# A change to a kernel

A Trainium2 kernel in raw Bass. Each change is traced through the code before it is run; then its result is given, and at the end why.

## The inputs

From the reference program:

~~~python
kernel_name = 'mk_decoder_preln_d1_seqx_r4_e0f460'
~~~

The reference program's inputs, by name, type and shape:

~~~text
x: float32 [16, 256, 512]
ctx_2048: float32 [16, 256, 512]
L0_attn_q_w: float32 [512, 512]
L0_attn_q_b: float32 [512]
L0_attn_k_w: float32 [512, 512]
L0_attn_k_b: float32 [512]
L0_attn_v_w: float32 [512, 512]
L0_attn_v_b: float32 [512]
L0_attn_o_w: float32 [512, 512]
L0_attn_o_b: float32 [512]
L0_xattn_ssm_kernel: float32 [32, 512]
L0_xattn_D: float32 [32]
L0_ffn_w_gate_up: float32 [2816, 512]
L0_ffn_w_down: float32 [512, 1408]
~~~

## The kernel

This version passes the check below. Parts that the changes do not touch are left out, as marked.

~~~python
from contextlib import ExitStack
import concourse.bass as bass
from concourse import mybir
F32 = mybir.dt.float32
F32R = mybir.dt.float32r
F16 = mybir.dt.float16
BF16 = mybir.dt.bfloat16
ALU = mybir.AluOpType
ACT = mybir.ActivationFunctionType
AX_X = mybir.AxisListType.X
P = 128
B, S, D = 16, 256, 512
TT, DT = S // P, D // P
H, HD = 16, 32
HPT = P // HD
# ... lines 16 to 18 left out
VW = HD + 1
VP = HD + 2
NH, HJ = 32, 8
LT = D // P
HB = 8
PAIRS = HJ * (HJ + 1) // 2
WRAP = HJ + HJ // 2
I_FF = 1408
CH = [(0, 512), (512, 512), (1024, 384)]
IT = I_FF // P
QMAX, EPS_Q = 127.0, 1e-8
MAGIC = 1.5 * 2.0 ** 23
def reached(eng, sem, value):
    if not isinstance(value, int) or value > 0:
        eng.wait_ge(sem, value)
def alone(eng, sem):
    eng.wait_ge(sem, 1)
# ... lines 36 to 59 left out
    x1d = nc.dram_tensor("x_after_attention", (B, S, D), F32, kind="Internal").ap()
    with ExitStack() as top:
        eye_f = top.enter_context(nc.sbuf_tensor("eye_f", [P, P], F32))
        eye_b = top.enter_context(nc.sbuf_tensor("eye_b", [P, P], BF16))
# ... lines 64 to 67 left out
def attention(nc, ctx, x, wqT, wkT, wvT, woT, bq, bk, bv, bo, eye, mask, x1d, eye_f, eye_b):
    sb = lambda n, s, d: ctx.enter_context(nc.sbuf_tensor(n, s, d))
    ps = lambda n, s, d: ctx.enter_context(nc.psum_tensor(n, s, d))
    sem = lambda n: ctx.enter_context(nc.semaphore(n))
# ... lines 72 to 170 left out
    with nc.Block() as block:
# ... lines 172 to 255 left out
        def _(pe):
# ... lines 257 to 266 left out
            def job(i, p, n, k, jobs, step, bank, x_done):
# ... lines 268 to 270 left out
                if name == "X":
                    pe.wait_ge(xn_done, (i + off) * TT + m + 1)
                    for t in range(DT):
                        mm = nc.tensor.transpose(bank[:, t * P:(t + 1) * P], x_n[:, m, t * P:(t + 1) * P], eye_f[:])
                    mm.then_inc(g_full, 1)
                if name == "A":
                    pe.wait_ge(attb_done, (i + off + 1) * HPT)
                    for t in range(DT):
                        mm = nc.tensor.transpose(bank[:, t * P:(t + 1) * P], att[1 - p][:, m, t * P:(t + 1) * P], eye_f[:])
                    mm.then_inc(g_full, 1)
                if name == "QK":
# ... lines 282 to 285 left out
                    for w, side in both:
                        mm = split3(bank[:, side * S:(side + 1) * S],
# ... lines 288 to 291 left out
                if name == "V":
                    q = (p + off) % 2
                    mm = split3(bank[:], lambda t: (xT_hi[q][:, t, m * P:(m + 1) * P], xT_lo[q][:, t, m * P:(m + 1) * P]),
# ... lines 295 to 297 left out
                if name == "O":
# ... lines 299 to 301 left out
                    mm = split3(bank[:], lambda t: (aT_hi[:, m, t, :], aT_lo[:, m, t, :]),
# ... lines 303 to 305 left out
            def scores(hn, h, p):
                reached(pe, exp_done, hn - 1)
                bank, (t, j) = s_ps[h % 2], divmod(h, HPT)
                for q0, w, at in ((0, P, 0), (P, S, P)):
                    nc.tensor.matmul(bank[:, at:at + w], q_st[p][:, j, t, q0:q0 + P], k_st[p][:, j, t, 0:w],
                                     start=True, stop=False)
                    mm = nc.tensor.matmul(bank[:, at + w - P:at + w], eye_b[:], mask_b[:], start=False, stop=True)
                mm.then_inc(s_full, 1)
            def turn(hn, h):
                pe.wait_ge(exp_done, hn + 1)
                reached(pe, plo_done, hn - 1)
                for c in range(3):
                    mm = nc.tensor.transpose(t_ps[h % 2][:, c * P:(c + 1) * P], prob[h % 2][:, c * P:(c + 1) * P], eye_f[:])
                mm.then_inc(t_full, 1)
            def values(hn, h, gn, p):
# ... lines 321 to 324 left out
                for q, tiles in ((0, ((0, 0),)), (1, ((0, 1), (1, 2)))):
                    dst = bank[:, (q * HPT + h % HPT) * VW:(q * HPT + h % HPT + 1) * VW]
                    for kt, c in tiles:
# ... lines 328 to 331 left out
                        mm = nc.tensor.matmul(dst, pl, v_hi[p][:, kt, h, 0:VW], start=False, stop=last)
# ... lines 333 to 369 left out
        def _(act):
# ... lines 371 to 388 left out
            def exps(hn, h):
                act.wait_ge(max_done, hn + 1)
                reached(act, t_full, hn - 1)
                for t, (at, w) in enumerate(((0, P), (P, S))):
                    ins = nc.scalar.activation(prob[h % 2][:, at:at + w], s_ps[h % 2][:, at:at + w], ACT.Exp,
                                               bias=negmax[:, h % 2, t:t + 1])
# ... lines 395 to 425 left out
        def _(dve):
# ... lines 427 to 451 left out
            def row_stats(i):
                dve.wait_ge(x_loaded, 16 * (i + 1))
                for t in range(TT):
                    ins = nc.vector.bn_stats(stats[:, t, :], x_in[:, t, :])
                ins.then_inc(raw_stats, 1)
                alone(dve, raw_stats)
                dve.wait_ge(raw_stats, i + 1)
                for t in range(TT):
                    ins = nc.vector.bn_aggr(mv[:, t, :], stats[:, t, :])
                ins.then_inc(stats_done, 1)
            def normalise(i, after):
                dve.wait_ge(rstd_done, i + 1)
                reached(dve, g_full, after)
                for t in range(TT):
                    nc.vector.tensor_scalar(x_n[:, t, :], x_in[:, t, :], mv[:, t, 0:1], rstd[:, t:t + 1],
                                            ALU.subtract, ALU.mult).then_inc(xn_done, 1)
# ... lines 468 to 473 left out
            def prob_low(hn, h):
                dve.wait_ge(phi_done, hn + 1)
                nc.vector.tensor_tensor(pT_lo[h % 2][:], t_ps[h % 2][:, 0:PCOL], pT_hi[h % 2][:],
                                        ALU.subtract).then_inc(plo_done, 1)
            def divide(gn, g, p):
                dve.wait_ge(pv_done, (gn + 1) * HPT)
                o = o_ps[:, 0:TT * HPT * VW].rearrange("p (t h c) -> p t h c", t=TT, h=HPT)
                nc.vector.reciprocal(rsum[:, g % 2], o[:, :, :, HD]).then_inc(rsum_done, 1)
# ... lines 482 to 526 left out
            for k, j in enumerate(JOBS_END):
                low(B, 0, n0 + k, j, g_ps[(n0 + k) % G], h0 + his(JOBS_END, k))
def mixer(nc, ctx, x1d, ctxr, kerpad, dvec, w1, w2, anti, out, eye_f, eye_b):
    sb = lambda n, s, d: ctx.enter_context(nc.sbuf_tensor(n, s, d))
    ps = lambda n, s, d: ctx.enter_context(nc.psum_tensor(n, s, d))
    sem = lambda n: ctx.enter_context(nc.semaphore(n))
    OT1, OT2 = w1.shape[0] // P, w2.shape[0] // P
    w1T = sb("w1T", [P, DT, 2 * I_FF], BF16)
    w2T = sb("w2T", [P, IT, D], BF16)
    s1_b = sb("s1_b", [P, 2 * I_FF], F32)
    s2_b = sb("s2_b", [P, D], F32)
# ... lines 538 to 549 stand in the diff
    x_q = sb("x_q", [P, D], F32)
    qT = [sb(f"qT{p}", [P, LT, 2, WRAP * HB], F32) for p in range(2)]
    prod = [sb(f"prod{p}", [P, 2, HJ * HJ * HB], F32) for p in range(2)]
    tree4 = sb("tree4", [P, 2, 4 * HJ * HB], F32)
    tree2 = sb("tree2", [P, 2, 2 * HJ * HB], F32)
# ... lines 555 to 566 stand in the diff
    up = sb("up", [P, I_FF], F32)
    hid = sb("hid", [P, I_FF], F32)
# ... lines 569 to 577 stand in the diff
    f_ps = [ps(f"f_ps{p}", [P, 512], F32) for p in range(2)]
# ... lines 579 to 585 stand in the diff
    y_full, prod_done = sem("y_full"), sem("prod_done")
# ... lines 587 to 596 stand in the diff
        for r in range(4):
            body(r, r % 2)
# ... lines 599 to 605 stand in the diff
        @block.sync
# ... lines 607 to 618 stand in the diff
                sp.dma_start(toep[p][:], kerpad[bass.ds(h, 1)].rearrange("h p f -> p (h f)")).then_inc(toep_loaded[p], 16)
            def load_res(h):
                alone(sp, started)
                reached(sp, x2_done, h)
                for half in range(2):
                    sp.dma_start(x_r[half * 64:half * 64 + 64, :], tokens(x1d, h, half)).then_inc(res_in, 16)
# ... lines 625 to 643 stand in the diff
        def _(pe):
            def conv(h, p, lt):
                if lt == 0:
                    pe.wait_ge(kv_done, h + 1)
                    pe.wait_ge(toep_done, h + 1)
                reached(pe, prod_done, h * LT + lt - 1)
                for half in range(2):
                    for mt in range(lt + 1):
                        mm = nc.tensor.matmul(y_ps[lt % 2][:, half, 0:PAIRS * HB], toep[p][:, (lt - mt) * P:(lt - mt + 1) * P],
                                              kv[p][:, 2 * mt + half, :], start=mt == 0, stop=mt == lt)
                mm.then_inc(y_full, 1)
            def queries(h):
                pe.wait_ge(xq_done, h + 1)
                reached(pe, x2_done, h - 1)
                for t in range(LT):
                    mm = nc.tensor.transpose(a_ps[:, t * P:(t + 1) * P], x_q[:, t * P:(t + 1) * P], eye_f[:])
                mm.then_inc(qt_full, 1)
            def mixed(h, p):
                pe.wait_ge(yT_done, (h + 1) * LT)
                reached(pe, down_done, h - 1)
                pe.wait_ge(qt_done, h + 2 if not (isinstance(h, int) and h == NH - 1) else NH)
                for t in range(LT):
# ... lines 666 to 740 stand in the diff
                q = a_ps[:].rearrange("p (t a c) -> p t a c", t=LT, a=2)
                for a in range(2):
                    nc.scalar.copy(qT[p][:, :, a, 0:64], q[:, :, a])
                    ins = nc.scalar.copy(qT[p][:, :, a, 64:96], q[:, :, a, 0:32])
                ins.then_inc(qt_done, 1)
            def tokens_out(h):
# ... lines 747 to 768 stand in the diff
            def inv_std(done, h, mv, var, var_done, rstd, rstd_done):
                pool.wait_ge(done, h + 1)
                nc.gpsimd.tensor_tensor(var[:], mv[:, 1:2], eps2[:], ALU.add).then_inc(var_done, 1)
                pool.wait_ge(var_done, h + 1)
                nc.gpsimd.tensor_tensor(rstd[:], var[:], half_neg2[:], ALU.pow).then_inc(rstd_done, 1)
            def tree(h, p, lt):
                n, w = h * LT + lt + 1, HJ * HB
                pool.wait_ge(prod_done, n)
                pr = prod[lt % 2]
                nc.gpsimd.tensor_tensor(tree4[:], pr[:, :, 0:4 * w], pr[:, :, 4 * w:8 * w], ALU.add).then_inc(t4_done, 1)
                pool.wait_ge(t4_done, n)
                nc.gpsimd.tensor_tensor(tree2[:], tree4[:, :, 0:2 * w], tree4[:, :, 2 * w:4 * w], ALU.add).then_inc(t2_done, 1)
                pool.wait_ge(t2_done, n)
                if lt == 0:
                    reached(pool, yt_full, h - 1)
                nc.gpsimd.tensor_tensor(yT[p][:, lt, :].rearrange("p (a c) -> p a c", a=2), tree2[:, :, 0:w],
                                        tree2[:, :, w:2 * w], ALU.add).then_inc(yT_done, 1)
            def outs(h, p):
# ... lines 787 to 832 stand in the diff
                                               in1=toep[p][:, 0:P], op0=ALU.mult, op1=ALU.add).then_inc(toep_done, 1)
            def shifted(tile, n, d0, nd):
                w = HJ * HB
                ap = tile[:, :, None, 0:w].broadcast_to([P, n, nd, w])
# ... lines 837 to 846 stand in the diff
                    dve.wait_ge(qt_done, h + 1)
                reached(dve, t4_done, h * LT + lt - 1)
                w = HJ * HB
                y, q, o = y_ps[lt % 2], qT[p][:, lt], prod[lt % 2]
                y4 = y[:, :, 0:4 * w].rearrange("p a (d c) -> p a d c", d=4)
                o_slots = o[:].rearrange("p a (s b) -> p a s b", b=HB)
                nc.vector.tensor_tensor(o[:, :, 0:4 * w].rearrange("p a (d c) -> p a d c", d=4), y4,
                                        shifted(q, 2, 0, 4), ALU.mult)
                ap = o[:, :, 0:3 * w].rearrange("p a (d c) -> p a d c", d=3)
                dims = [list(a) for a in ap.ap]
                dims[2][0] = 9 * HB
                nc.vector.tensor_tensor(bass.AP(ap.tensor, ap.offset + 33 * HB, dims), y4[:, :, 1:4, :],
                                        q[:, :, None, 0:w].broadcast_to([P, 2, 3, w]), ALU.mult)
                y5 = y[:, :, 4 * w:4 * w + w // 2]
# ... lines 861 to 877 stand in the diff
                reached(dve, out_done, h - 1)
# ... lines 879 to 938 stand in the diff
        sem = lambda n: ctx.enter_context(nc.semaphore(n))
        n_all = OT1 + OT2
        raw1 = sb("raw1", [P, OT1, D], F32)
        raw2 = sb("raw2", [P, OT2, I_FF], F32)
        rows = [sb(f"rows{p}", [P, I_FF], F32) for p in range(2)]
        ints = [sb(f"ints{p}", [P, I_FF], BF16) for p in range(2)]
        ones = sb("ones", [P, P], F32)
        diag = [sb(f"diag{p}", [P, P], F32) for p in range(2)]
        wmax, scale, inv = (sb(n, [P, n_all], F32) for n in ("wmax", "scale", "inv"))
        turn_ps = [ps(f"turn_ps{p}", [P, 1024], BF16) for p in range(4)]
        sc_ps = [ps(f"sc_ps{p}", [P, 512], F32) for p in range(2)]
# ... lines 950 to 952 left out
        diag_done, spread, spread_out = sem("diag_done"), sem("spread"), sem("spread_out")
# ... lines 954 to 958 left out
        raw = lambda n: raw1[:, n, :] if n < OT1 else raw2[:, n - OT1, :]
        with nc.Block() as block:
            @block.sync
            def _(sp):
                for g in range(G1):
                    sp.dma_start(raw1[:, g * per:(g + 1) * per], w1[g * per * P:(g + 1) * per * P].rearrange("(t p) d -> p t d", p=P)).then_inc(loaded1, 16)
                    if g == 0:
                        sp.wait_ge(loaded1, 16)
                sp.dma_start(raw2[:], w2.rearrange("(t p) d -> p t d", p=P)).then_inc(loaded2, 16)
                sp.dma_start(anti_s[:], anti).then_inc(small, 16)
                sp.dma_start(d_b[:], dvec.broadcast_to([P, NH])).then_inc(small, 16)
                sp.wait_ge(small, 32)
# ... lines 971 to 976 stand in the diff
            def _(dve):
                groups = [(raw1[:, g * per:(g + 1) * per], g * per, per, loaded1, 16 * (g + 1)) for g in range(G1)]
                groups.append((raw2[:], OT1, OT2, loaded2, 16))
                def scales(k):
                    src, n0, n, s, v = groups[k]
                    cols = slice(n0, n0 + n)
                    dve.wait_ge(s, v)
                    nc.vector.tensor_reduce(wmax[:, cols], src, AX_X, ALU.max, apply_absolute_value=True).then_inc(max_done, 1)
                    dve.wait_ge(max_done, k + 1)
                    nc.vector.tensor_scalar(scale[:, cols], wmax[:, cols], 1.0 / QMAX, EPS_Q, ALU.mult, ALU.max).then_inc(scale_done, 1)
                    dve.wait_ge(scale_done, k + 1)
                    nc.vector.reciprocal(inv[:, cols], scale[:, cols]).then_inc(inv_done, 1)
                def take(k):
# ... lines 990 to 992 left out
                    dst = w1T[:, :, n * P:(n + 1) * P] if n < OT1 else w2T[:, b:b + nb, (n - OT1) * P:(n - OT1 + 1) * P]
                    nc.vector.tensor_copy(dst, src).then_inc(taken, 1)
                for n in range(n_all):
# ... lines 996 to 999 left out
                    nc.vector.tensor_scalar(ints[n % 2][:, 0:width(n)], rows[n % 2][:, 0:width(n)], MAGIC, None,
                                            ALU.subtract).then_inc(int_done, 1)
                    reached(dve, spread, n - 1)
                    nc.vector.tensor_scalar(diag[n % 2][:], eye_f[:], scale[:, n:n + 1], None, ALU.mult).then_inc(diag_done, 1)
                    if n > 0:
                        for k in range(first_piece[n - 1], first_piece[n]):
                            take(k)
                for k in range(first_piece[n_all - 1], len(pieces)):
                    take(k)
            @block.scalar
            def _(act):
# ... lines 1011 to 1017 stand in the diff
                    nc.scalar.activation(rows[n % 2][:, 0:width(n)], raw(n), ACT.Copy, bias=MAGIC,
                                         scale=inv[:, n:n + 1]).then_inc(row_done, 1)
                    if n > 0:
                        spread_copy(n - 1)
                spread_copy(n_all - 1)
            @block.tensor
            def _(pe):
                pe.wait_ge(ones_set, 1)
                for n in range(n_all):
                    pe.wait_ge(int_done, n + 1)
                    for k in range(first_piece[n], first_piece[n + 1]):
                        _, b, nb = pieces[k]
                        reached(pe, taken, k - 3)
                        for t in range(nb):
                            mm = nc.tensor.transpose(turn_ps[k % 4][:, t * P:(t + 1) * P], ints[n % 2][:, (b + t) * P:(b + t + 1) * P], eye_b[:])
                        mm.then_inc(turned, 1)
                    pe.wait_ge(diag_done, n + 1)
                    reached(pe, spread_out, n - 1)
                    nc.tensor.matmul(sc_ps[n % 2][:, 0:P], ones[:], diag[n % 2][:], start=True, stop=True).then_inc(spread, 1)
# ... lines 1037 to 1065 left out
~~~

## The check

Each version is built for the chip and then run in the instruction-level simulator with its race detector on. The run must end, and the outputs must be finite and agree with the reference within bounds. A version can fail by a data race, a semaphore race, a deadlock, NaN or inf, wrong values, a read of memory that it has not written, or a refusal by the build. The simulator fills memory that was never written with NaN and refuses most reads of bytes that still belong to an earlier tile. The race detector takes semaphore waits and drains, with what follows from them, as order. Queue order serves between TensorE's matmuls and transposes, except in the row-tile case below; on another engine it does not order a compute instruction's write after an earlier compute instruction's read, whatever the distance. It also counts as data races, when nothing orders them, two engines on one PSUM bank and 32-partition quadrant, reads included; two matmuls from different row tiles of one tiling mode into one bank and quadrant; and two Pool instructions in which different Q7 cores both read or both write the same 16 partitions, the cores being counted from each operand's start partition. A wait on an engine's compute instruction covers its earlier compute instructions. Most reads of SBUF or PSUM bytes last written under another tensor's name are refused, padding included.

## Change 1, to the kernel above

~~~diff
--- before.py
+++ after.py
@@ -538,12 +538,14 @@
     anti_s = sb("anti_s", [P, P], F32)
     d_b = sb("d_b", [P, NH], F32)
     half_neg2 = sb("half_neg2", [P, 1], F32)
+    minus_one = sb("minus_one", [P, 1], F32)
+    least = sb("least", [P, 1], F32)
     eps2 = sb("eps2", [P, 1], F32)
-    ffn_weights(nc, w1, w2, dvec, anti, w1T, w2T, s1_b, s2_b, anti_s, d_b, half_neg2, eps2, eye_f, eye_b, OT1, OT2)
+    ffn_weights(nc, w1, w2, dvec, anti, w1T, w2T, s1_b, s2_b, anti_s, d_b, half_neg2, minus_one, least, eps2, eye_f, eye_b, OT1, OT2)
     tokens = lambda t, h, half: t[half * HB:(half + 1) * HB, bass.ds(h * HJ, HJ), :].rearrange("b i d -> i b d")
-    x_ln = sb("x_ln", [P, D], F32)
+    x_ln = [sb(f"x_ln{p}", [P, D], F32) for p in range(2)]
     x_r = sb("x_r", [P, D], F32)
-    c_in = sb("c_in", [P, LT * 2, WRAP * HB], F32)
+    c_in = [sb(f"c_in{p}", [P, LT * 2, WRAP * HB], F32) for p in range(2)]
     toep = [sb(f"toep{p}", [P, D], F32) for p in range(2)]
     kv = [sb(f"kv{p}", [P, LT * 2, PAIRS * HB], F32) for p in range(2)]
     st2, mv2, var2, rstd2 = sb("st2", [P, 6], F32), sb("mv2", [P, 2], F32), sb("var2", [P, 1], F32), sb("rstd2", [P, 1], F32)
@@ -555,12 +557,12 @@
     yT = [sb(f"yT{p}", [P, LT, P], F32) for p in range(2)]
     x2 = [sb(f"x2_{p}", [P, D], F32) for p in range(2)]
     st3, mv3, var3, rstd3 = sb("st3", [P, 6], F32), sb("mv3", [P, 2], F32), sb("var3", [P, 1], F32), sb("rstd3", [P, 1], F32)
-    x_v = sb("x_v", [P, D], F32)
+    neg_mean = sb("neg_mean", [P, 1], F32)
+    x_c = sb("x_c", [P, D], F32)
     x_t = sb("x_t", [P, D], F32)
     x_i = sb("x_i", [P, D], BF16)
-    amax = sb("amax", [P, 1], F32)
+    amax, vmax, v_rec, x_mul = (sb(n, [P, 1], F32) for n in ("amax", "vmax", "v_rec", "x_mul"))
     sx = [sb(f"sx{p}", [P, 1], F32) for p in range(2)]
-    sx_inv = sb("sx_inv", [P, 1], F32)
     xiT = sb("xiT", [P, DT, P], BF16)
     gate = sb("gate", [P, I_FF], F32)
     silu = sb("silu", [P, I_FF], F32)
@@ -569,9 +571,8 @@
     hid_t = sb("hid_t", [P, I_FF], F32)
     hid_i = sb("hid_i", [P, I_FF], BF16)
     hiT = sb("hiT", [P, IT, P], BF16)
-    hmax, htmp = sb("hmax", [P, 1], F32), sb("htmp", [P, 1], F32)
-    sh = [sb(f"sh{p}", [P, 1], F32) for p in range(2)]
-    sh_rec, sh_inv = sb("sh_rec", [P, 1], F32), sb("sh_inv", [P, 1], F32)
+    hmax3, hmax = sb("hmax3", [P, len(CH)], F32), sb("hmax", [P, 1], F32)
+    sh, sh_rec, sh_inv = (sb(n, [P, 1], F32) for n in ("sh", "sh_rec", "sh_inv"))
     down = sb("down", [P, D], F32)
     y_out = sb("y_out", [P, D], F32)
     y_ps = [ps(f"y_ps{p}", [P, 2, 512], F32) for p in range(2)]
@@ -579,7 +580,8 @@
     a_ps = ps("a_ps", [P, 512], F32)
     b_ps = ps("b_ps", [P, 1024], BF16)
     started = sem("started")
-    ln_loaded, res_in, ctx_loaded, toep_loaded = sem("ln_loaded"), sem("res_in"), sem("ctx_loaded"), [sem(f"toep_loaded{p}") for p in range(2)]
+    ln_loaded, ctx_loaded, toep_loaded = ([sem(f"{n}{p}") for p in range(2)] for n in ("ln_loaded", "ctx_loaded", "toep_loaded"))
+    res_in = sem("res_in")
     st2_done, mv2_done, var2_done, rstd2_done, xq_done = (sem(n) for n in ("st2_done", "mv2_done", "var2_done", "rstd2_done", "xq_done"))
     kv_done, toep_done = sem("kv_done"), sem("toep_done")
     qt_full, qt_done = sem("qt_full"), sem("qt_done")
@@ -587,10 +589,12 @@
     t4_done, t2_done, yT_done = sem("t4_done"), sem("t2_done"), sem("yT_done")
     yt_full, x2_done = sem("yt_full"), sem("x2_done")
     st3_done, mv3_done, var3_done, rstd3_done = (sem(n) for n in ("st3_done", "mv3_done", "var3_done", "rstd3_done"))
-    xv_done, amax_done, sx_done, sxi_done, xt_done, xi_done = (sem(n) for n in ("xv_done", "amax_done", "sx_done", "sxi_done", "xt_done", "xi_done"))
+    nm_done, xc_done, amax_done, vmax_done, vrec_done, sx_done, xmul_done, xt_done, xi_done = (
+        sem(n) for n in ("nm_done", "xc_done", "amax_done", "vmax_done", "vrec_done", "sx_done", "xmul_done", "xt_done", "xi_done"))
     xi_full, xiT_done = sem("xi_full"), sem("xiT_done")
     f_full, gate_done, silu_done, up_done, hid_done = (sem(n) for n in ("f_full", "gate_done", "silu_done", "up_done", "hid_done"))
-    hmax_done, htmp_done, sh_done, shr_done, shi_done = (sem(n) for n in ("hmax_done", "htmp_done", "sh_done", "shr_done", "shi_done"))
+    hmax3_done, hmax_done, sh_done, shr_done, shi_done = (
+        sem(n) for n in ("hmax3_done", "hmax_done", "sh_done", "shr_done", "shi_done"))
     ht_done, hi_done, hi_full, hiT_done = sem("ht_done"), sem("hi_done"), sem("hi_full"), sem("hiT_done")
     d_full, down_done, out_done, out_stored = sem("d_full"), sem("down_done"), sem("out_done"), sem("out_stored")
     def rounds(eng, body):
@@ -599,7 +603,7 @@
         with eng.Fori(4, NH - 3, 2) as r:
             body(r, 0, loop=True)
             body(r + 1, 1, loop=True)
-        for r in range(NH - 2, NH + 2):
+        for r in range(NH - 2, NH + 3):
             body(r, r % 2)
     live = lambda h, loop: loop or (isinstance(h, int) and 0 <= h < NH)
     with nc.Block() as block:
@@ -607,12 +611,12 @@
         def _(sp):
             def load_prep(h, p):
                 alone(sp, started)
-                reached(sp, xq_done, h)
+                reached(sp, xq_done, h - 1)
                 for half in range(2):
-                    sp.dma_start(x_ln[half * 64:half * 64 + 64, :], tokens(x1d, h, half)).then_inc(ln_loaded, 16)
+                    sp.dma_start(x_ln[p][half * 64:half * 64 + 64, :], tokens(x1d, h, half)).then_inc(ln_loaded[p], 16)
                 alone(sp, started)
-                reached(sp, kv_done, h)
-                sp.dma_start(c_in[:], ctxr[bass.ds(h, 1)].rearrange("h p m c -> p (h m) c")).then_inc(ctx_loaded, 16)
+                reached(sp, kv_done, h - 1)
+                sp.dma_start(c_in[p][:], ctxr[bass.ds(h, 1)].rearrange("h p m c -> p (h m) c")).then_inc(ctx_loaded[p], 16)
             def load_toep(h, p):
                 alone(sp, started)
                 reached(sp, y_full, (h - 1) * LT)
@@ -625,19 +629,20 @@
             sp.sem_inc(started, 1)
             load_prep(0, 0)
             load_toep(0, 0)
+            load_prep(1, 1)
             load_res(0)
             def body(r, p, loop=False):
                 if live(r + 1, loop):
                     load_toep(r + 1, 1 - p)
-                if live(r + 1, loop):
-                    load_prep(r + 1, 1 - p)
+                if live(r + 2, loop):
+                    load_prep(r + 2, p)
+                if live(r - 3, loop):
+                    alone(sp, started)
+                    sp.wait_ge(out_done, r - 2)
+                    for half in range(2):
+                        sp.dma_start(tokens(out, r - 3, half), y_out[half * 64:half * 64 + 64, :]).then_inc(out_stored, 16)
                 if live(r, loop) and not (isinstance(r, int) and r == 0):
                     load_res(r)
-                if live(r - 2, loop):
-                    alone(sp, started)
-                    sp.wait_ge(out_done, r - 1)
-                    for half in range(2):
-                        sp.dma_start(tokens(out, r - 2, half), y_out[half * 64:half * 64 + 64, :]).then_inc(out_stored, 16)
             rounds(sp, body)
             sp.wait_ge(out_stored, 32 * NH)
         @block.tensor
@@ -666,75 +671,110 @@
                     mm = nc.tensor.transpose(a_ps[:, t * P:(t + 1) * P], yT[p][:, t, :], eye_f[:])
                 mm.then_inc(yt_full, 1)
             def hidden_turned(h, part):
-                if part == 0:
-                    pe.wait_ge(hi_done, h + 1)
-                    pe.wait_ge(xiT_done, h + 1)
+                pe.wait_ge(hi_done, h * 3 + part + 1)
+                if part == 1:
+                    pe.wait_ge(xiT_done, min(h + 2, NH) if isinstance(h, int) else h + 2)
+                    reached(pe, hiT_done, h * 3 - 1)
                 else:
-                    pe.wait_ge(hiT_done, h * 2 + 1)
-                for k, t in enumerate(range(8) if part == 0 else range(8, IT)):
-                    mm = nc.tensor.transpose(b_ps[:, k * P:(k + 1) * P], hid_i[:, t * P:(t + 1) * P], eye_b[:])
+                    reached(pe, hiT_done, h * 3 if part == 0 else h * 3 + 1)
+                half = 512 * (1 - part % 2)
+                for k, t in enumerate(range(4 * part, min(4 * part + 4, IT))):
+                    mm = nc.tensor.transpose(b_ps[:, half + k * P:half + (k + 1) * P], hid_i[:, t * P:(t + 1) * P], eye_b[:])
                 mm.then_inc(hi_full, 1)
             def tokens_turned(h):
                 pe.wait_ge(xi_done, h + 1)
-                reached(pe, hiT_done, h * 2)
+                reached(pe, hiT_done, h * 3 - 4)
                 for t in range(DT):
                     mm = nc.tensor.transpose(b_ps[:, t * P:(t + 1) * P], x_i[:, t * P:(t + 1) * P], eye_b[:])
                 mm.then_inc(xi_full, 1)
-            def gate_up(h):
-                pe.wait_ge(xiT_done, h + 1)
-                for c, (at, w) in enumerate(CH):
-                    for side, free in ((0, gate_done), (1, up_done)):
-                        reached(pe, free, h * 3 + c)
-                        for t in range(DT):
-                            mm = nc.tensor.matmul(f_ps[side][:, 0:w], xiT[:, t, :], w1T[:, t, side * I_FF + at:side * I_FF + at + w],
-                                                  start=t == 0, stop=t == DT - 1)
-                        mm.then_inc(f_full, 1)
-            def project_down(h):
-                pe.wait_ge(hiT_done, h * 2 + 2)
-                if isinstance(h, int):
-                    pe.wait_ge(qt_done, min(h + 4, NH))
-                    pe.wait_ge(x2_done, min(h + 2, NH))
-                else:
-                    pe.wait_ge(qt_done, h + 4)
-                for t in range(IT):
+            def gate_up(h, c):
+                at, w = CH[c]
+                if c == 0:
+                    pe.wait_ge(xiT_done, h + 1)
+                for side, free in ((0, gate_done), (1, up_done)):
+                    reached(pe, free, h * 3 + c)
+                    for t in range(DT):
+                        mm = nc.tensor.matmul(f_ps[side][:, 0:w], xiT[:, t, :], w1T[:, t, side * I_FF + at:side * I_FF + at + w],
+                                              start=t == 0, stop=t == DT - 1)
+                    mm.then_inc(f_full, 1)
+            def project_down(h, part):
+                pe.wait_ge(hiT_done, h * 3 + part + 1)
+                if part == 0:
+                    if isinstance(h, int):
+                        pe.wait_ge(qt_done, min(h + 4, NH))
+                        pe.wait_ge(x2_done, min(h + 2, NH))
+                    else:
+                        pe.wait_ge(qt_done, h + 4)
+                for t in range(4 * part, min(4 * part + 4, IT)):
                     mm = nc.tensor.matmul(a_ps[:], hiT[:, t, :], w2T[:, t, :], start=t == 0, stop=t == IT - 1)
-                mm.then_inc(d_full, 1)
+                if part == 2:
+                    mm.then_inc(d_full, 1)
             queries(0)
             def body(r, p, loop=False):
+                conv_live, down_live = live(r, loop), live(r - 2, loop)
+                if conv_live:
+                    conv(r, p, 0)
+                if down_live:
+                    gate_up(r - 2, 0)
+                if conv_live:
+                    conv(r, p, 1)
+                if down_live:
+                    gate_up(r - 2, 1)
                 if live(r - 1, loop):
                     mixed(r - 1, 1 - p)
-                if live(r, loop):
-                    conv(r, p, 0)
-                    conv(r, p, 1)
-                if live(r - 2, loop):
-                    hidden_turned(r - 2, 0)
-                if live(r, loop):
+                if down_live:
+                    gate_up(r - 2, 2)
+                if conv_live:
                     conv(r, p, 2)
-                if live(r - 2, loop):
-                    hidden_turned(r - 2, 1)
                 if live(r + 1, loop):
                     queries(r + 1)
-                if live(r, loop):
+                if conv_live:
                     conv(r, p, 3)
-                if live(r - 2, loop):
-                    project_down(r - 2)
                 if live(r - 1, loop):
                     tokens_turned(r - 1)
-                    gate_up(r - 1)
+                if down_live:
+                    hidden_turned(r - 2, 0)
+                    hidden_turned(r - 2, 1)
+                    project_down(r - 2, 0)
+                    hidden_turned(r - 2, 2)
+                    project_down(r - 2, 1)
+                    project_down(r - 2, 2)
             rounds(pe, body)
         @block.scalar
         def _(act):
-            def round_hidden(h, p):
-                act.wait_ge(shi_done, h + 1)
-                nc.scalar.activation(hid_t[:], hid[:], ACT.Copy, bias=MAGIC, scale=sh_inv[:, 0:1]).then_inc(ht_done, 1)
-                act.wait_ge(ht_done, h + 1)
-                reached(act, hi_full, h * 2)
-                nc.scalar.activation(hid_i[:], hid_t[:], ACT.Copy, bias=-MAGIC).then_inc(hi_done, 1)
+            def center(h, p):
+                act.wait_ge(nm_done, h + 1)
+                nc.scalar.activation(x_c[:], x2[p][:], ACT.Identity, bias=neg_mean[:, 0:1]).then_inc(xc_done, 1)
+            def round_tokens(h):
+                act.wait_ge(xmul_done, h + 1)
+                nc.scalar.activation(x_t[:], x_c[:], ACT.Copy, bias=MAGIC, scale=x_mul[:, 0:1]).then_inc(xt_done, 1)
+                act.wait_ge(xt_done, h + 1)
+                reached(act, xi_full, h)
+                nc.scalar.activation(x_i[:], x_t[:], ACT.Copy, bias=-MAGIC).then_inc(xi_done, 1)
+            def round_hidden(h):
+                def scaled(c):
+                    at, w = CH[c]
+                    if c == 0:
+                        act.wait_ge(shi_done, h + 1)
+                    nc.scalar.activation(hid_t[:, at:at + w], hid[:, at:at + w], ACT.Copy, bias=MAGIC,
+                                         scale=sh_inv[:, 0:1]).then_inc(ht_done, 1)
+                def whole(c):
+                    at, w = CH[c]
+                    act.wait_ge(ht_done, h * 3 + c + 1)
+                    reached(act, hi_full, h * 3 + c - 2)
+                    nc.scalar.activation(hid_i[:, at:at + w], hid_t[:, at:at + w], ACT.Copy, bias=-MAGIC).then_inc(hi_done, 1)
+                scaled(0)
+                scaled(1)
+                whole(0)
+                scaled(2)
+                whole(1)
+                whole(2)
             def hidden_out(h, part):
-                act.wait_ge(hi_full, h * 2 + part + 1)
+                act.wait_ge(hi_full, h * 3 + part + 1)
                 reached(act, d_full, h)
-                t0, n = ((0, 8), (8, IT - 8))[part]
-                nc.scalar.copy(hiT[:, t0:t0 + n, :], b_ps[:, 0:n * P].rearrange("p (t c) -> p t c", t=n)).then_inc(hiT_done, 1)
+                n, half = min(4, IT - 4 * part), 512 * (1 - part % 2)
+                nc.scalar.copy(hiT[:, 4 * part:4 * part + n, :],
+                               b_ps[:, half:half + n * P].rearrange("p (t c) -> p t c", t=n)).then_inc(hiT_done, 1)
             def queries_out(h, p):
                 act.wait_ge(qt_full, h + 1)
                 reached(act, prod_done, (h - 1) * LT)
@@ -747,22 +787,29 @@
                 act.wait_ge(xi_full, h + 1)
                 reached(act, f_full, h * 6)
                 nc.scalar.copy(xiT[:], b_ps[:, 0:D].rearrange("p (t c) -> p t c", t=DT)).then_inc(xiT_done, 1)
-            def silus(h, p):
-                for c, (at, w) in enumerate(CH):
-                    act.wait_ge(gate_done, h * 3 + c + 1)
-                    reached(act, hid_done, h * 3 + c - 2)
-                    nc.scalar.activation(silu[:, at:at + w], gate[:, at:at + w], ACT.Silu, scale=sx[p][:, 0:1]).then_inc(silu_done, 1)
+            def silus(h, p, c):
+                at, w = CH[c]
+                act.wait_ge(gate_done, h * 3 + c + 1)
+                reached(act, hid_done, h * 3 + c - 2)
+                nc.scalar.activation(silu[:, at:at + w], gate[:, at:at + w], ACT.Silu, scale=sx[p][:, 0:1]).then_inc(silu_done, 1)
             queries_out(0, 0)
             def body(r, p, loop=False):
                 if live(r - 2, loop):
-                    round_hidden(r - 2, p)
-                    hidden_out(r - 2, 0)
-                    hidden_out(r - 2, 1)
+                    for c in range(len(CH)):
+                        silus(r - 2, p, c)
+                if live(r - 1, loop):
+                    center(r - 1, 1 - p)
                 if live(r + 1, loop):
                     queries_out(r + 1, 1 - p)
                 if live(r - 1, loop):
+                    round_tokens(r - 1)
+                if live(r - 2, loop):
+                    round_hidden(r - 2)
+                if live(r - 1, loop):
                     tokens_out(r - 1)
-                    silus(r - 1, 1 - p)
+                if live(r - 2, loop):
+                    for part in range(3):
+                        hidden_out(r - 2, part)
             rounds(act, body)
         @block.gpsimd
         def _(pool):
@@ -787,46 +834,58 @@
                 pool.wait_ge(down_done, h + 1)
                 reached(pool, out_stored, h * 32)
                 nc.gpsimd.tensor_tensor(y_out[:], down[:], x2[p][:], ALU.add).then_inc(out_done, 1)
-            def hiddens(h):
-                for c, (at, w) in enumerate(CH):
-                    pool.wait_ge(silu_done, h * 3 + c + 1)
-                    pool.wait_ge(up_done, h * 3 + c + 1)
-                    if c == 0:
-                        reached(pool, ht_done, h)
-                    nc.gpsimd.tensor_tensor(hid[:, at:at + w], silu[:, at:at + w], up[:, at:at + w], ALU.mult).then_inc(hid_done, 1)
+            def hiddens(h, c):
+                at, w = CH[c]
+                pool.wait_ge(silu_done, h * 3 + c + 1)
+                pool.wait_ge(up_done, h * 3 + c + 1)
+                reached(pool, ht_done, h * 3 + c - 2)
+                nc.gpsimd.tensor_tensor(hid[:, at:at + w], silu[:, at:at + w], up[:, at:at + w], ALU.mult).then_inc(hid_done, 1)
+            def negate_mean(h):
+                pool.wait_ge(mv3_done, h + 1)
+                nc.gpsimd.tensor_tensor(neg_mean[:], mv3[:, 0:1], minus_one[:], ALU.mult).then_inc(nm_done, 1)
             inv_std(mv2_done, 0, mv2, var2, var2_done, rstd2, rstd2_done)
             def body(r, p, loop=False):
-                if live(r - 1, loop):
-                    inv_std(mv3_done, r - 1, mv3, var3, var3_done, rstd3, rstd3_done)
-                if live(r, loop):
-                    tree(r, p, 0)
+                conv_live, ffn_live = live(r, loop), live(r - 2, loop)
+                if live(r - 3, loop):
+                    outs(r - 3, 1 - p)
                 if live(r + 1, loop):
                     inv_std(mv2_done, r + 1, mv2, var2, var2_done, rstd2, rstd2_done)
-                if live(r, loop):
+                if conv_live:
+                    tree(r, p, 0)
+                if ffn_live:
+                    hiddens(r - 2, 0)
+                if conv_live:
                     tree(r, p, 1)
+                if live(r - 1, loop):
+                    negate_mean(r - 1)
+                    inv_std(mv3_done, r - 1, mv3, var3, var3_done, rstd3, rstd3_done)
+                if ffn_live:
+                    hiddens(r - 2, 1)
+                    hiddens(r - 2, 2)
+                if conv_live:
                     tree(r, p, 2)
                     tree(r, p, 3)
-                if live(r - 2, loop):
-                    outs(r - 2, p)
-                if live(r - 1, loop):
-                    hiddens(r - 1)
             rounds(pool, body)
         @block.vector
         def _(dve):
             def row_stats(h, x, st, st_done, mv, mv_done):
+                count = h + 1
+                if not isinstance(h, int):
+                    dve.lower_val(count)
                 nc.vector.bn_stats(st[:], x[:]).then_inc(st_done, 1)
                 alone(dve, st_done)
-                dve.wait_ge(st_done, h + 1)
+                dve.wait_ge(st_done, count)
                 nc.vector.bn_aggr(mv[:], st[:]).then_inc(mv_done, 1)
+            def ln_stats(h, p):
+                dve.wait_ge(ln_loaded[p], 16 * (h + 2 - p))
+                row_stats(h, x_ln[p], st2, st2_done, mv2, mv2_done)
             def prepare(h, p):
-                dve.wait_ge(ln_loaded, 32 * (h + 1))
-                row_stats(h, x_ln, st2, st2_done, mv2, mv2_done)
-                dve.wait_ge(ctx_loaded, 16 * (h + 1))
-                w = HJ * HB
+                dve.wait_ge(ctx_loaded[p], 8 * (h + 2 - p))
+                w, c = HJ * HB, c_in[p]
                 nc.vector.tensor_tensor(kv[p][:, :, 0:4 * w].rearrange("p m (d c) -> p m d c", d=4),
-                                        c_in[:, :, None, 0:w].broadcast_to([P, 2 * LT, 4, w]),
-                                        shifted(c_in, 2 * LT, 0, 4), ALU.mult)
-                nc.vector.tensor_tensor(kv[p][:, :, 4 * w:], c_in[:, :, 0:w // 2], c_in[:, :, w // 2:w],
+                                        c[:, :, None, 0:w].broadcast_to([P, 2 * LT, 4, w]),
+                                        shifted(c, 2 * LT, 0, 4), ALU.mult)
+                nc.vector.tensor_tensor(kv[p][:, :, 4 * w:], c[:, :, 0:w // 2], c[:, :, w // 2:w],
                                         ALU.mult).then_inc(kv_done, 1)
                 dve.wait_ge(toep_loaded[p], 8 * (h + 2 - p))
                 nc.vector.scalar_tensor_tensor(out=toep[p][:, 0:P], in0=anti_s[:], scalar=d_b[:, bass.ds(h, 1)],
@@ -837,10 +896,10 @@
                 dims = [list(a) for a in ap.ap]
                 dims[2][0] = HB
                 return bass.AP(ap.tensor, ap.offset + d0 * HB, dims)
-            def normalise(h):
+            def normalise(h, p):
                 dve.wait_ge(rstd2_done, h + 1)
                 reached(dve, qt_full, h)
-                nc.vector.tensor_scalar(x_q[:], x_ln[:], mv2[:, 0:1], rstd2[:, 0:1], ALU.subtract, ALU.mult).then_inc(xq_done, 1)
+                nc.vector.tensor_scalar(x_q[:], x_ln[p][:], mv2[:, 0:1], rstd2[:, 0:1], ALU.subtract, ALU.mult).then_inc(xq_done, 1)
             def products(h, p, lt):
                 dve.wait_ge(y_full, h * LT + lt + 1)
                 if lt == 0:
@@ -861,17 +920,21 @@
                 nc.vector.tensor_tensor(o_slots[:, :, 32:60:9, :], y5.rearrange("p a (i b) -> p a i b", b=HB),
                                         q[:, :, w // 2:w].rearrange("p a (i b) -> p a i b", b=HB), ALU.mult)
                 nc.vector.tensor_tensor(o[:, :, 60 * HB:], y5, q[:, :, 0:w // 2], ALU.mult).then_inc(prod_done, 1)
+            def hidden_max(h, c):
+                at, w = CH[c]
+                dve.wait_ge(hid_done, h * 3 + c + 1)
+                nc.vector.tensor_reduce(hmax3[:, c:c + 1], hid[:, at:at + w], AX_X, ALU.max,
+                                        apply_absolute_value=True).then_inc(hmax3_done, 1)
             def hidden_scale(h, p):
-                dve.wait_ge(hid_done, 3 * (h + 1))
-                nc.vector.tensor_reduce(hmax[:], hid[:], AX_X, ALU.max, apply_absolute_value=True).then_inc(hmax_done, 1)
+                dve.wait_ge(hmax3_done, 3 * (h + 1))
+                nc.vector.tensor_reduce(hmax[:], hmax3[:], AX_X, ALU.max).then_inc(hmax_done, 1)
                 dve.wait_ge(hmax_done, h + 1)
-                nc.vector.tensor_scalar(htmp[:], hmax[:], sx[p][:, 0:1], 1.0 / QMAX, ALU.mult, ALU.mult).then_inc(htmp_done, 1)
-                dve.wait_ge(htmp_done, h + 1)
-                nc.vector.tensor_scalar(sh[p][:], htmp[:], EPS_Q, None, ALU.max).then_inc(sh_done, 1)
+                nc.vector.scalar_tensor_tensor(out=sh[:], in0=hmax[:], scalar=sx[p][:, 0:1], in1=least[:],
+                                               op0=ALU.mult, op1=ALU.max).then_inc(sh_done, 1)
                 dve.wait_ge(sh_done, h + 1)
-                nc.vector.reciprocal(sh_rec[:], sh[p][:]).then_inc(shr_done, 1)
+                nc.vector.reciprocal(sh_rec[:], sh[:]).then_inc(shr_done, 1)
                 dve.wait_ge(shr_done, h + 1)
-                nc.vector.tensor_tensor(sh_inv[:], sh_rec[:], sx[p][:], ALU.mult).then_inc(shi_done, 1)
+                nc.vector.tensor_scalar(sh_inv[:], sx[p][:], sh_rec[:, 0:1], QMAX, ALU.mult, ALU.mult).then_inc(shi_done, 1)
             def second_residual(h, p):
                 dve.wait_ge(yt_full, h + 1)
                 dve.wait_ge(res_in, 32 * (h + 1))
@@ -879,60 +942,74 @@
                 nc.vector.tensor_tensor(x2[p][:], a_ps[:], x_r[:], ALU.add).then_inc(x2_done, 1)
                 dve.wait_ge(x2_done, h + 1)
                 row_stats(h, x2[p], st3, st3_done, mv3, mv3_done)
-            def round_tokens(h, p):
+            def token_max(h):
+                dve.wait_ge(xc_done, h + 1)
+                nc.vector.tensor_reduce(amax[:], x_c[:], AX_X, ALU.max, apply_absolute_value=True).then_inc(amax_done, 1)
+            def token_scale(h, p):
+                dve.wait_ge(amax_done, h + 1)
                 dve.wait_ge(rstd3_done, h + 1)
-                nc.vector.tensor_scalar(x_v[:], x2[p][:], mv3[:, 0:1], rstd3[:, 0:1], ALU.subtract, ALU.mult).then_inc(xv_done, 1)
-                dve.wait_ge(xv_done, h + 1)
-                nc.vector.tensor_reduce(amax[:], x_v[:], AX_X, ALU.max, apply_absolute_value=True).then_inc(amax_done, 1)
-                dve.wait_ge(amax_done, h + 1)
-                nc.vector.tensor_scalar(sx[p][:], amax[:], 1.0 / QMAX, EPS_Q, ALU.mult, ALU.max).then_inc(sx_done, 1)
-                dve.wait_ge(sx_done, h + 1)
-                nc.vector.reciprocal(sx_inv[:], sx[p][:]).then_inc(sxi_done, 1)
-                dve.wait_ge(sxi_done, h + 1)
-                nc.vector.tensor_scalar(x_t[:], x_v[:], sx_inv[:, 0:1], MAGIC, ALU.mult, ALU.add).then_inc(xt_done, 1)
-                dve.wait_ge(xt_done, h + 1)
-                reached(dve, xi_full, h)
-                nc.vector.tensor_scalar(x_i[:], x_t[:], MAGIC, None, ALU.subtract).then_inc(xi_done, 1)
-            def down_scaled(h, p):
+                nc.vector.scalar_tensor_tensor(out=vmax[:], in0=amax[:], scalar=rstd3[:, 0:1], in1=least[:],
+                                               op0=ALU.mult, op1=ALU.max).then_inc(vmax_done, 1)
+                dve.wait_ge(vmax_done, h + 1)
+                nc.vector.reciprocal(v_rec[:], vmax[:]).then_inc(vrec_done, 1)
+                nc.vector.tensor_scalar(sx[p][:], vmax[:], 1.0 / QMAX, None, ALU.mult).then_inc(sx_done, 1)
+                dve.wait_ge(vrec_done, h + 1)
+                nc.vector.tensor_scalar(x_mul[:], rstd3[:], v_rec[:, 0:1], QMAX, ALU.mult, ALU.mult).then_inc(xmul_done, 1)
+            def down_scaled(h):
                 dve.wait_ge(d_full, h + 1)
                 reached(dve, out_done, h)
-                nc.vector.scalar_tensor_tensor(out=down[:], in0=a_ps[:], scalar=sh[p][:, 0:1], in1=s2_b[:],
+                nc.vector.scalar_tensor_tensor(out=down[:], in0=a_ps[:], scalar=sh[:, 0:1], in1=s2_b[:],
                                                op0=ALU.mult, op1=ALU.mult).then_inc(down_done, 1)
-            def gate_up_scaled(h):
-                for c, (at, w) in enumerate(CH):
-                    dve.wait_ge(f_full, h * 6 + 2 * c + 1)
-                    reached(dve, silu_done, h * 3 + c - 2)
-                    nc.vector.tensor_tensor(gate[:, at:at + w], f_ps[0][:, 0:w], s1_b[:, at:at + w], ALU.mult).then_inc(gate_done, 1)
-                    dve.wait_ge(f_full, h * 6 + 2 * c + 2)
-                    reached(dve, hid_done, h * 3 + c - 2)
-                    nc.vector.tensor_tensor(up[:, at:at + w], f_ps[1][:, 0:w], s1_b[:, I_FF + at:I_FF + at + w],
-                                            ALU.mult).then_inc(up_done, 1)
+            def gate_up_scaled(h, c):
+                at, w = CH[c]
+                dve.wait_ge(f_full, h * 6 + 2 * c + 1)
+                reached(dve, silu_done, h * 3 + c - 2)
+                nc.vector.tensor_tensor(gate[:, at:at + w], f_ps[0][:, 0:w], s1_b[:, at:at + w], ALU.mult).then_inc(gate_done, 1)
+                dve.wait_ge(f_full, h * 6 + 2 * c + 2)
+                reached(dve, hid_done, h * 3 + c - 2)
+                nc.vector.tensor_tensor(up[:, at:at + w], f_ps[1][:, 0:w], s1_b[:, I_FF + at:I_FF + at + w],
+                                        ALU.mult).then_inc(up_done, 1)
+            ln_stats(0, 0)
             prepare(0, 0)
-            normalise(0)
+            normalise(0, 0)
             def body(r, p, loop=False):
-                if live(r - 2, loop):
-                    hidden_scale(r - 2, p)
+                conv_live, ffn_live = live(r, loop), live(r - 2, loop)
+                if live(r - 3, loop):
+                    down_scaled(r - 3)
+                if live(r + 1, loop):
+                    ln_stats(r + 1, 1 - p)
+                if conv_live:
+                    products(r, p, 0)
+                if ffn_live:
+                    gate_up_scaled(r - 2, 0)
+                if live(r + 1, loop):
+                    normalise(r + 1, 1 - p)
+                if conv_live:
+                    products(r, p, 1)
+                if ffn_live:
+                    gate_up_scaled(r - 2, 1)
                 if live(r - 1, loop):
                     second_residual(r - 1, 1 - p)
-                if live(r, loop):
-                    products(r, p, 0)
+                if ffn_live:
+                    gate_up_scaled(r - 2, 2)
+                    hidden_max(r - 2, 0)
+                if live(r - 1, loop):
+                    token_max(r - 1)
+                if ffn_live:
+                    hidden_max(r - 2, 1)
+                if live(r - 1, loop):
+                    token_scale(r - 1, 1 - p)
+                if conv_live:
+                    products(r, p, 2)
+                if ffn_live:
+                    hidden_max(r - 2, 2)
+                    hidden_scale(r - 2, p)
                 if live(r + 1, loop):
                     prepare(r + 1, 1 - p)
-                if live(r - 1, loop):
-                    round_tokens(r - 1, 1 - p)
-                if live(r, loop):
-                    products(r, p, 1)
-                if live(r + 1, loop):
-                    normalise(r + 1)
-                if live(r, loop):
-                    products(r, p, 2)
+                if conv_live:
                     products(r, p, 3)
-                if live(r - 2, loop):
-                    down_scaled(r - 2, p)
-                if live(r - 1, loop):
-                    gate_up_scaled(r - 1)
             rounds(dve, body)
-def ffn_weights(nc, w1, w2, dvec, anti, w1T, w2T, s1_b, s2_b, anti_s, d_b, half_neg2, eps2, eye_f, eye_b, OT1, OT2):
+def ffn_weights(nc, w1, w2, dvec, anti, w1T, w2T, s1_b, s2_b, anti_s, d_b, half_neg2, minus_one, least, eps2, eye_f, eye_b, OT1, OT2):
     with ExitStack() as ctx:
         sb = lambda n, s, d: ctx.enter_context(nc.sbuf_tensor(n, s, d))
         ps = lambda n, s, d: ctx.enter_context(nc.psum_tensor(n, s, d))
@@ -971,6 +1048,8 @@
             @block.gpsimd
             def _(pool):
                 nc.gpsimd.memset(half_neg2[:], -0.5)
+                nc.gpsimd.memset(minus_one[:], -1.0)
+                nc.gpsimd.memset(least[:], QMAX * EPS_Q)
                 nc.gpsimd.memset(eps2[:], EPS_LN)
                 nc.gpsimd.memset(ones[:], 1.0).then_inc(ones_set, 1)
             @block.vector
@@ -1011,7 +1090,7 @@
                 def spread_copy(n):
                     act.wait_ge(spread, n + 1)
                     dst = s1_b[:, n * P:(n + 1) * P] if n < OT1 else s2_b[:, (n - OT1) * P:(n - OT1 + 1) * P]
-                    nc.scalar.copy(dst, sc_ps[n % 2][:, 0:P]).then_inc(spread_out, 1)
+                    nc.scalar.activation(dst, sc_ps[n % 2][:, 0:P], ACT.Copy, scale=1.0 if n < OT1 else 1.0 / QMAX).then_inc(spread_out, 1)
                 for n in range(n_all):
                     act.wait_ge(inv_done, min(n // per, 2) + 1)
                     reached(act, int_done, n - 1)
~~~

### Trace

1. Hunks in the diff's order.
- Buffers: `x_ln` and `c_in` become pairs. `minus_one` and `least` are new, written by memset in `ffn_weights`. `neg_mean`, `x_c`, `vmax`, `v_rec`, `x_mul` and `hmax3` are new, and `sh` becomes single.
- Semaphores: `ln_loaded` and `ctx_loaded` become pairs, and there are new per-step semaphores.
- `rounds`: the tail runs to `NH + 2`.
- sync: `load_prep` runs two rounds ahead, and stores are one round later.
- tensor: `hidden_turned` becomes three parts in halves of `b_ps`, `gate_up` moves to round r-2 in chunks, and `project_down` is split in three.
- scalar: centring and rounding of tokens move here, and hidden rounding goes by chunk.
- gpsimd and vector: work is regrouped by chunk, and `down_scaled` and `outs` run at r-3.
- weights: `spread_copy` folds 1/QMAX into `s2_b`.

2. Do the paired DMA counts agree? For h=0, p=0 two loads give 32, and the wait is `16 * (h + 2 - p)` = 32. For h=1, p=1 it is 32, for h=2 it is 64, and for h=31, p=1 it is 512 = 16 loads rounds of 32. For `ctx_loaded`, `8 * (h + 2 - p)` gives 16, 16, 32. Both agree. Reuse of `x_ln[p]` at h waits `xq_done` >= h-1, which is normalise(h-2), the last reader. `c_in[p]` waits `kv_done` >= h-1, which is prepare(h-2). Closed.

3. Can the load order deadlock? In sync body r, `load_prep(r + 2, p)` needs normalise(r) and prepare(r), both in vector body r-1. The store of r-3 needs outs(r-3), first in gpsimd body r, fed by `down_scaled(r - 3)`, first in vector body r, fed by project_down(r-3) in tensor body r-1. `load_res(r)` needs second_residual(r-1), fed by the previous round's load. No cycle appears. In the last round, r=34, only stores, `down_scaled(31)` and `outs(31)` remain.

4. Is `a_ps` still serial? In tensor body r the order is mixed(r-1), queries(r+1), project_down(r-2). mixed waits `down_done` >= r-2, which is down_scaled(r-3). queries waits `x2_done` >= r. project_down waits `qt_done` >= r+2. Every reader has finished before the next writer. The waits close it.

5. Are `f_ps` and its consumers ordered? gate_up(h, c) waits `gate_done` and `up_done` >= 3h+c, so the previous chunk is out. `gate` and `up` chunks wait `silu_done` and `hid_done` >= 3h+c-2, the same chunk of h-1. `hid` waits `ht_done` >= 3h+c-2, and `scaled` ran only after `shi_done`, hence after every hidden_max. `xiT` is overwritten after `f_full` >= 6h. All close.

6. Same-engine rewrites on scalar: does anything order them, since the queue does not order a write after a read? `hid_t` chunk c at h follows the read in whole(c) of h-1. That read's `hi_done` was waited by the tensor queue, whose `hi_full` was waited in `hidden_out(h - 1, ...)`. `x_t` has the same chain through `xi_full` in tokens_out. `x_c` has `act.wait_ge(xt_done, h + 1)`. On vector, `sh` is rewritten after down_scaled of the previous h. At r=33 the path is `down_done`, outs(30), then hiddens(31) behind the same gpsimd wait, then `hid_done`. Ordered.

7. Are new operands written and legal? `minus_one` and `least` are memset under their names before use. `sx[p]` is read by silus with no wait on `sx_done`, but round_tokens waited `xmul_done`, a later vector instruction that covers it. The arithmetic also agrees: vmax = max(amax·rstd, 127·1e-8), sx = vmax/127, x_mul = rstd·127/vmax. For hidden, sh = max(hmax·sx, 127·1e-8) with 1/127 moved into `s2_b`. No fault.

8. How large is `b_ps`? It is [128, 1024] BF16, 2048 bytes per partition. The Trainium skill's PSUM page gives a bank as 2 KiB, and it states that a collision goes by bank and quadrant, not by address, a PE write against another engine's read at disjoint columns included. The eight banks go to `y_ps` 4, `f_ps` 2, `a_ps` 1 and `b_ps` 1, so both halves share one bank. Any transpose into one half must be ordered against a scalar copy out of the other.

9. What orders `hidden_turned(r - 2, 0)` after the token copy? Take r=2. The tensor queue issues `tokens_turned(1)`, which increments `xi_full` to 2, then `hidden_turned(0, 0)`. Its waits are `pe.wait_ge(hi_done, h * 3 + part + 1)`, i.e. 1, and `reached(pe, hiT_done, h * 3 ...)`, i.e. 0, which issues no wait. On scalar, body 2 runs round_tokens(1), then round_hidden(0), which raises `hi_done` to 3, and only then tokens_out(1), reading `b_ps[:, 0:D]` after `xi_full` >= 2. So `hi_done` comes from before the copy. The only `xiT_done` wait, `pe.wait_ge(xiT_done, min(h + 2, NH) ...)`, sits under `part == 1`. The transposes into columns 512 to 1023 and the scalar read of columns 0 to 511 have no path between them, on one bank and all four quadrants.

10. Is the next part any better? `hidden_turned(0, 1)` waits `hi_done` >= 2, `xiT_done` >= 2 and `hiT_done` >= -1, so nothing holds it behind `hidden_out(0, 0)`, which reads columns 512 to 1023 while columns 0 to 511 are written. `hidden_turned(0, 2)` waits `hiT_done` >= 1, so it can run beside hidden_out(0, 1). For h=1 at r=3 the pattern repeats with `hiT_done` >= 3 for part 0 and >= 2 for part 1.

11. Does the token write at the round's start have it too? `tokens_turned(h)` waits `hiT_done` >= 3h-4. At h=2, in r=3, that is 2: hidden_out(0, 0) and (0, 1) are done but (0, 2) may still be reading. However, other waits may order it: `xi_done` 3 comes from scalar body 3, after hidden_out(0, 2) on the scalar queue, and a wait on an engine's compute instruction covers its earlier compute instructions. This one is therefore ordered. Steps 9 and 10 have no such cover, since there the read follows the awaited instruction.

12. In the passing code the bank was handed over each time: part 0 waited `xiT_done`, part 1 `hiT_done`, and the token transpose `hiT_done` at 2h. The change orders by half, which is enough for bytes but not for the bank.

13. Weighing: counts, deadlock, arithmetic and initial writes hold. The fault is the tensor write against the scalar read in the single `b_ps` bank, first met in round 2 between hidden_turned(0, 0) and tokens_out(1). The missing order is independent of timing. The forecast is a data race reported as a PSUM bank conflict.

Verdict before the run: it fails with a data race (chance of passing: 4 in 100).

### Result

The version failed with a data race.

~~~text
PsumBankConflict: PSUM bank conflict (core 0): Activation READ(b_ps) and the earlier PE WRITE(b_ps) both use PSUM bank 7, partitions 0-31, and nothing orders them: the earlier instruction is PE instruction #6934 and engine Activation is only synchronized with PE instructions through #6930.
Prior Instruction I-6726 :  PE Matmult out=[dt.bfloat16@b_ps_set+896:[[1024, 128], [1, 128]]] in=[dt.bfloat16@eye_b_set:[[128, 128], [1, 128]], dt.bfloat16@hid_i_set+384:[[1408, 128], [1, 128]]] start_tensor_calc=True stop_tensor_calc=True is_transpose=True tile_size=(128, 128) tile_position=(0, 0)  update:S[hi_full]++1
Current Instruction I-7555 : ACT TensorCopy wait:S[f_full]>=6 out=[dt.bfloat16@xiT_set:[[512, 128], [1, 512]]] in=[dt.bfloat16@b_ps_set:[[1024, 128], [1, 512]]]  update:S[xiT_done]++1
~~~

## Trying a fix

Steps 9 and 10 found it. PE I-6726 (#6934) is the fourth transpose of `hidden_turned(0, 0)`: +896 = 512 + 3 * 128. Activation I-7555, with `f_full` >= 6, is `tokens_out(1)`, synchronized only through #6930. Every hidden part must wait for the preceding copy out of the bank.

~~~diff
--- before.py
+++ after.py
@@ -673,9 +673,8 @@
             def hidden_turned(h, part):
                 pe.wait_ge(hi_done, h * 3 + part + 1)
-                if part == 1:
+                if part == 0:
                     pe.wait_ge(xiT_done, min(h + 2, NH) if isinstance(h, int) else h + 2)
-                    reached(pe, hiT_done, h * 3 - 1)
                 else:
-                    reached(pe, hiT_done, h * 3 if part == 0 else h * 3 + 1)
+                    pe.wait_ge(hiT_done, h * 3 + part)
                 half = 512 * (1 - part % 2)
                 for k, t in enumerate(range(4 * part, min(4 * part + 4, IT))):
~~~

Part 0 now follows the token copy, and parts 1 and 2 follow the copies of parts 0 and 1, so transposes and scalar reads of `b_ps` alternate. Each awaited copy needs only transposes issued earlier, and at h = 31 the count is capped at `NH`, so no deadlock appears. The next `tokens_turned` is behind `project_down`'s wait for the third copy. The remaining risk is a fault past round 2 that the first stop hid. Chance of passing: 88 in 100.

The patched version passed the check.

The pass confirms that ordering the bank's accesses was enough; the patched version was not run on a chip. The patch cures the fault but gives up the overlap between half buffers. The part 1 and 2 waits were not tested alone. The forecast's "needs only transposes issued earlier" is false: `tokens_out` also awaits `f_full`, `hidden_out` also `d_full`, both raised by earlier matmuls. `tokens_turned` keeps its loose count, covered by other waits.

## Why change 1 failed

The deciding rule is the PSUM page's in the Trainium skill: a TensorE write and a ScalarE read in one bank and quadrant collide even at disjoint columns. Before the change, part 0 waited for `xiT_done` at h + 1, part 1 for the copy of part 0, and the next token transpose for both hidden copies.

On a chip. Accesses that overlap raise `PSUM_COLLISION` and mostly read wrong data: harm, not run.

The trace in hindsight. The real cause was reached. Step 9 decided it, resting on step 8's bank count (4 + 2 + 1 + 1). Step 11 is false in "the token write at the round's start": `tokens_turned(r - 1)` comes after `conv(r, p, 3)`, just before `hidden_turned(r - 2, 0)`. Its finding of order stands, through `xi_done` 3, and `project_down(0, 2)` had already awaited `hiT_done` 3. Step 9's "The only `xiT_done` wait" holds only within `hidden_turned`: `gate_up(0, 0)` also waits on it in round 2, but at 1, which covers `tokens_out(0)` and not `tokens_out(1)`.

Step 10's further conflicts between `hidden_turned` and `hidden_out` follow from the code but are not named by the message. The patched version orders them too. The failing run stopped before it could settle the deadlock and value checks of steps 3 and 7; the patched version, which leaves those lines alone apart from its new waits, ended with values within bounds.

To carry over. When a change splits one PSUM tile into halves so that a TensorE write and another engine's read can overlap, check whether the halves share a 2 KiB bank; if they do, and the two accesses touch the same 32-partition quadrant, each such pair needs an order, by a wait of the write on the read or of the read on the write.
